# Windowed attention, convolution, batch norm and convolution stacks on 96x96 images

A Trainium2 kernel in raw Bass, and a series of changes to it. Each change is traced through the code, then its result is given.

The kernel runs in stages (load, group norm, window attention, convolution, batch norm, convolution stacks). Each stage programs the engines that it uses separately and orders them with counted semaphores. The attention stage steps over quads of windows: the scalar engine normalises into `xn`, the tensor engine projects into PSUM banks 0 to 2, gpsimd and the vector engine rotate and scale, and ring slots are freed by counts such as `qk` and `v`. The stack stage works on strips of four tiles of 384 columns. The tensor engine's `mix`, `dense` and `fold` fill `ps_a`, `ps_f` and the five banks of `acc(k)`, while the scalar and vector engines evacuate them, keep old rows in rings and signal per tile or per strip.

## The inputs

The reference program's inputs, by name, type and shape:

~~~text
x: float32 [4, 96, 96, 128]
L0_conv_W_qkv: float32 [128, 384]
L0_conv_b_qkv: float32 [384]
L0_conv_W_proj: float32 [128, 128]
L0_conv_b_proj: float32 [128]
L1_conv_w: float32 [3, 3, 4, 128]
L1_conv_b: float32 [128]
L1_conv_gamma: float32 [128]
L1_conv_beta: float32 [128]
L2_conv_w1: float32 [1, 1, 128, 32]
L2_conv_b1: float32 [1, 1, 1, 32]
L2_conv_w2: float32 [3, 3, 128, 32]
L2_conv_b2: float32 [1, 1, 1, 32]
L2_conv_w3: float32 [1, 1, 128, 1]
L2_conv_b3: float32 [1, 1, 1, 1]
L3_conv_w1: float32 [1, 1, 128, 32]
L3_conv_b1: float32 [1, 1, 1, 32]
L3_conv_w2: float32 [3, 3, 128, 32]
L3_conv_b2: float32 [1, 1, 1, 32]
L3_conv_w3: float32 [1, 1, 128, 1]
L3_conv_b3: float32 [1, 1, 1, 1]
~~~

## The kernel

This version passes the check below. Parts that the changes do not touch are left out, as marked.

~~~python
from contextlib import ExitStack
import numpy as np
import concourse.bass as bass
from concourse import mybir
F32 = mybir.dt.float32
F32R = mybir.dt.float32r
ALU = mybir.AluOpType
ACT = mybir.ActivationFunctionType
AX = mybir.AxisListType
P = 128
SIDE = 96
IMG = SIDE * SIDE
BANK = 512
HEADS, HD, WIN = 8, 16, 64
QUAD = 4 * WIN
ROW_STEPS = SIDE // 16
STEPS = ROW_STEPS * ROW_STEPS
ROLL = 4
FAR = 3.0e38
TR = 4
TILE = TR * SIDE
TILES = IMG // TILE
PITCH = SIDE + 2
C_ID, C_GAVG = 0, 128
C_SAME, C_OWN, C_END = 256, 352, 592
T_CQ, T_SQ, T_CK, T_SK, T_LIM, T_END = 0, 64, 128, 192, 256, 320
# ... lines 27 to 50 left out
def wait(eng, sem, n):
    if not isinstance(n, int) or n > 0:
        eng.wait_ge(sem, n)
# ... lines 54 to 60 left out
class Shared:
    def __init__(self, nc, ctx, images):
# ... lines 63 to 69 left out
        self.psum = ctx.enter_context(nc.psum_tensor("banks", [P, 8, BANK], F32))
        self.bank = [self.psum[:, i, :] for i in range(8)]
    def sb(self, ctx, name, shape, dt=F32):
        return ctx.enter_context(self.nc.sbuf_tensor(name, shape, dt))
    def sem(self, name):
        self.sems.append(self.nc.alloc_semaphore(name=name))
        return self.sems[-1]
# ... lines 77 to 80 left out
def is_prologue(q):
    return isinstance(q, int) and q < 2
def split_product(nc, out, w_hi, w_lo, x_hi, x_lo, start=True, stop=True):
    nc.tensor.matmul(out, w_hi, x_hi, start=start, stop=False)
    nc.tensor.matmul(out, w_hi, x_lo, start=False, stop=False)
    return nc.tensor.matmul(out, w_lo, x_hi, start=False, stop=stop)
def as_f32(ap):
    return ap.bitcast(F32)
LOAD_T = 8
LOAD_RING = 3
CHUNKS = 2 * LOAD_RING
def load_stage(sh, x_dram, const_dram):
    nc = sh.nc
    rounds = sh.tokens // (LOAD_RING * LOAD_T * P)
    with ExitStack() as ctx:
# ... lines 96 to 102 left out
        def _(sp):
            sp.dma_start(sh.const[:, :], const_dram).then_inc(const_in, 16)
            with sp.Fori(0, rounds) as g:
                for i in range(LOAD_RING):
                    sp.wait_ge(turned, g * CHUNKS + 2 * i + 2)
                    sp.dma_start(raw[:, i], x_v[:, i, :, bass.ds(g, 1), :].rearrange("p t g c -> p (t g) c"))\
                        .then_inc(raw_in[i], 16)
        @block.tensor
        def _(pe):
            pe.sem_inc(turned, CHUNKS)
            pe.wait_ge(const_in, 16)
            with pe.Fori(0, rounds) as g:
                for n in range(CHUNKS):
                    i, half = n // 2, n % 2
                    if half == 0:
                        pe.wait_ge(raw_in[i], g * 16 + 16)
                    pe.wait_ge(kept, g * CHUNKS + n + 1)
                    for t in range(4):
                        last = nc.tensor.transpose(
                            sh.bank[n][:, t * P:(t + 1) * P], raw[:, i, 4 * half + t, :],
                            sh.const[:, C_ID:C_ID + P])
                    last.then_inc(turned, 1)
        @block.scalar
        def _(act):
            act.sem_inc(kept, CHUNKS)
            with act.Fori(0, rounds) as g:
                for n in range(CHUNKS):
                    chunk = g * CHUNKS + n
                    act.wait_ge(turned, chunk + 1 + CHUNKS)
                    nc.scalar.activation(sh.x[:, bass.ds(chunk * BANK, BANK)], sh.bank[n][:, :],
                                         ACT.Copy).then_inc(kept, 1)
        @block.vector
        def _(dve):
            with dve.Fori(0, rounds) as g:
                for n in range(CHUNKS):
                    chunk = g * CHUNKS + n
                    dve.wait_ge(kept, chunk + 1 + CHUNKS)
                    nc.vector.bn_stats(sh.stats[:, bass.ds(chunk * 6, 6)],
                                       sh.x[:, bass.ds(chunk * BANK, BANK)]).then_inc(counted, 1)
def rsqrt_steps(nc, link, act_sqrt, out, v, t1, t2, eps):
    link(nc.vector.tensor_scalar(t1, v, eps, None, ALU.add))
# ... lines 144 to 149 left out
def group_norm_stage(sh, tag, chunks, centre_only=False):
    nc, B = sh.nc, sh.images
    with ExitStack() as ctx:
# ... lines 153 to 160 left out
        def _(pe):
            pe.wait_ge(to_average, 1)
            nc.tensor.matmul(mean_ps, gavg, t3[:, :], start=True, stop=True).then_inc(averaged, 1)
            pe.wait_ge(to_average, 2)
            nc.tensor.matmul(var_ps, gavg, t2[:, :], start=True, stop=True).then_inc(averaged, 1)
        @block.scalar
        def _(act):
            act.wait_ge(asked, 1)
            nc.scalar.activation(t2[:, :], t1[:, :], ACT.Sqrt).then_inc(rooted, 1)
        @block.vector
        def _(dve):
            link = Chain(dve, chain)
            for b in range(B):
                link(nc.vector.bn_aggr(agg[:, b, :], sh.stats[:, b * chunks * 6:(b + 1) * chunks * 6]))
            nc.vector.tensor_copy(t3[:, :], agg[:, :, 0]).then_inc(to_average, 1)
            dve.wait_ge(averaged, 1)
            link(nc.vector.tensor_copy(sh.gshift[:, 0:B], mean_ps))
            link(nc.vector.tensor_tensor(t1[:, :], t3[:, :], sh.gshift[:, 0:B], ALU.subtract))
            link(nc.vector.tensor_tensor(t1[:, :], t1[:, :], t1[:, :], ALU.mult))
            nc.vector.tensor_tensor(t2[:, :], t1[:, :], agg[:, :, 1], ALU.add).then_inc(to_average, 1)
            dve.wait_ge(averaged, 2)
            def act_sqrt(out, v):
                dve.sem_inc(asked, 1)
                dve.wait_ge(rooted, 1)
            rsqrt_steps(nc, link, act_sqrt, sh.gscale[:, 0:B], var_ps, t1[:, :], t2[:, :], 1e-5)
            if centre_only:
                link(nc.vector.tensor_scalar(sh.gshift[:, 0:B], sh.gshift[:, 0:B], -1.0, None, ALU.mult))
            else:
                link(nc.vector.scalar_tensor_tensor(sh.gshift[:, 0:B], sh.gshift[:, 0:B], -1.0,
                                                    sh.gscale[:, 0:B], ALU.mult, ALU.mult))
# ... lines 191 to 203 left out
            return (self.b - 1) * TILES + ((ROW_STEPS - 1) * 4 + 1 + i) % TILES
        return self.b * TILES + (self.r - 1) * 4 + 1 + i
def attention_stage(sh, w_dram, b_dram, tables_dram, x_rows):
    nc, B = sh.nc, sh.images
    with ExitStack() as ctx:
        w = sh.sb(ctx, "at_w", [P, 6 * P])
        tables = sh.sb(ctx, "at_tables", [P, T_END])
        bias = sh.sb(ctx, "at_bias", [P, 6])
        b_out = sh.sb(ctx, "at_b_out", [P, 1])
        w_v, w_p = w[:, 4 * P:5 * P], w[:, 5 * P:6 * P]
        xn = [sh.sb(ctx, f"at_xn{i}", [P, QUAD]) for i in range(2)]
        turn = [sh.sb(ctx, f"at_turn{i}", [P, QUAD]) for i in range(4)]
        q_r = [sh.sb(ctx, f"at_q{i}", [P, QUAD]) for i in range(2)]
        k_r = [sh.sb(ctx, f"at_k{i}", [P, QUAD]) for i in range(2)]
        k_bd = [sh.sb(ctx, f"at_k_bd{i}", [P, HEADS // 2, QUAD]) for i in range(2)]
        v_bd = [sh.sb(ctx, f"at_v_bd{i}", [P, 4, 4, 2 * HD]) for i in range(3)]
        prob = [[sh.sb(ctx, f"at_prob{i}{p}", [P, HEADS, WIN]) for p in range(2)] for i in range(2)]
        prob_t = [sh.sb(ctx, f"at_prob_t{p}", [P, 4, P]) for p in range(2)]
        top = [sh.sb(ctx, f"at_top{p}", [P, HEADS]) for p in range(2)]
        total = [sh.sb(ctx, f"at_total{p}", [P, HEADS]) for p in range(2)]
        inv = [[sh.sb(ctx, f"at_inv{i}{p}", [P, HEADS]) for p in range(2)] for i in range(2)]
        o_buf = [sh.sb(ctx, f"at_o{i}", [P, 16 * SIDE]) for i in range(2)]
        ps_q, ps_k, ps_s, ps_t, ps_p = sh.bank[0], sh.bank[1], sh.psum[:, 3:5, :], sh.bank[5:7], sh.bank[7]
        ps_v, ps_o = sh.bank[2][:, 0:QUAD], sh.bank[2][:, QUAD:2 * QUAD]
        s = {n: sh.sem(f"at_{n}") for n in (
            "w_in", "bv_done", "b_out", "zeroed", "xn", "v", "k",
            "qk", "k_turned", "q_kept", "q_turned",
            "q_r", "k_r", "v_bd", "scores", "limited", "top", "shifted", "exped", "summed", "inv",
            "normed", "turned", "copied", "pv", "o_buf", "projected", "added",
            "counted", "gathered")}
        kbd_in = [sh.sem(f"at_kbd_in{i}") for i in range(2)]
        last_step = B * STEPS + 2
        def all_steps(eng, prologue, step, tail):
            prologue()
            for b in range(B):
                for r in range(ROW_STEPS):
                    row = BlockRow(b, r)
                    for j in range(ROW_STEPS):
                        step(row.number * ROW_STEPS + j, j, row)
            tail(BlockRow(B, 0))
        block = ctx.enter_context(nc.Block())
        @block.sync
        def _(sp):
            sp.dma_start(w[:, :], w_dram).then_inc(s["w_in"], 16)
            sp.dma_start(bias[:, :], b_dram).then_inc(s["w_in"], 16)
            sp.dma_start(tables[:, :], tables_dram).then_inc(s["w_in"], 16)
            sp.wait_ge(s["zeroed"], 5)
            def spread(q, i):
                sp.wait_ge(s["k_r"], q + 1)
# ... lines 253 to 257 left out
            def prologue():
                spread(0, 0)
                spread(1, 1)
            def step(n, j, row):
                spread(n + 2, j % 2)
                at = row.r * ROW_STEPS + j - ROW_STEPS
                if row.b and at >= 0 and at % 2 == 0 and at // 2 < ROW_COPIES:
                    sp.wait_ge(s["added"], TILES * row.b + 1)
                    to, source = row_copy(sh, x_rows, row.b - 1, at // 2)
                    sp.dma_start(to, source).then_inc(s["gathered"], 16)
# ... lines 268 to 271 left out
        @block.gpsimd
        def _(pool):
            for i in range(3):
                pool.memset(v_bd[i][:, :, :, :], 0.0).then_inc(s["zeroed"], 1)
            for i in range(2):
                pool.memset(k_bd[i][:, :, :], 0.0).then_inc(s["zeroed"], 1)
            def rotate_k(q, i):
                pool.wait_ge(s["k_turned"], q + 1)
                if not is_prologue(q):
                    pool.wait_ge(kbd_in[i], (q - i) * 64)
                nc.gpsimd.tensor_tensor(k_r[i][:, :], turn[2][:, :], turn[3][:, :],
                                        ALU.add).then_inc(s["k_r"], 1)
            def rotate_q(q, i):
                pool.wait_ge(s["q_kept"], q + 1)
                for m, at in ((0, T_CQ), (1, T_SQ)):
                    grid = turn[m][:, :].rearrange("p (w n) -> p w n", w=4)
                    last = nc.gpsimd.tensor_tensor(
                        grid, grid, tables[:, at:at + WIN].unsqueeze(1).broadcast_to([P, 4, WIN]), ALU.mult)
                last.then_inc(s["q_turned"], 1)
                pool.wait_ge(s["q_turned"], q + 1)
                if not is_prologue(q):
                    pool.wait_ge(s["scores"], q - 1)
                nc.gpsimd.tensor_tensor(q_r[i][:, :], turn[0][:, :], turn[1][:, :],
                                        ALU.add).then_inc(s["q_r"], 1)
            def prologue():
                for q in range(2):
                    rotate_k(q, q)
                    rotate_q(q, q)
            def step(n, j, row):
                i = j % 2
                rotate_k(n + 2, i)
                for p in range(2):
                    pool.wait_ge(s["inv"], 2 * n + p + 1)
                    nc.gpsimd.tensor_tensor(
                        prob[i][p][:, :, :], prob[i][p][:, :, :],
                        inv[i][p][:, :].unsqueeze(2).broadcast_to([P, HEADS, WIN]),
                        ALU.mult).then_inc(s["normed"], 1)
                rotate_q(n + 2, i)
            all_steps(pool, prologue, step, lambda row: None)
        @block.scalar
        def _(act):
            act.wait_ge(s["w_in"], 48)
            act.wait_ge(s["zeroed"], 3)
            act.sem_inc(s["copied"], 2)
            act.sem_inc(s["o_buf"], 1)
            def normalise_x(q, i, image, col):
                wait(act, s["qk"], q - 1)
                wait(act, s["v"], q - 1)
                nc.scalar.activation(xn[i][:, :], sh.x[:, bass.ds(col, QUAD)], ACT.Identity,
                                     scale=sh.gscale[:, bass.ds(image, 1)],
                                     bias=sh.gshift[:, bass.ds(image, 1)]).then_inc(s["xn"], 1)
            def keep_v(q, k):
                act.wait_ge(s["v"], q + 1)
                if not is_prologue(q):
                    act.wait_ge(s["pv"], q - 1)
                for half in range(2):
                    rows = slice(WIN * half, WIN * (half + 1))
# ... lines 329 to 332 left out
            def keep_q(q):
                act.wait_ge(s["qk"], q + 1)
                wait(act, s["q_r"], q)
                for m in range(2):
                    last = nc.scalar.activation(turn[m][:, :], ps_q[:, m * QUAD:(m + 1) * QUAD],
                                                ACT.Identity, bias=bias[:, m:m + 1])
                last.then_inc(s["q_kept"], 1)
            def keep_o(n, half, j):
                act.wait_ge(s["pv"], n + 2)
                o = o_buf[half][:, :].rearrange("p (r e c f) -> p r e c f", e=2, c=SIDE // 2, f=2)
# ... lines 343 to 374 left out
            def turn_back(n, p):
                act.wait_ge(s["turned"], n * 2 + p + 5)
                act.wait_ge(s["pv"], n + 1)
                nc.scalar.activation(prob_t[p][:, :, :], ps_t[p][:, :].rearrange("p (h n) -> p h n", h=4),
                                     ACT.Copy).then_inc(s["copied"], 1)
            def tail(row):
                n = B * STEPS - 1
                for p in range(2):
                    turn_back(n, p)
                keep_o(n, 1, ROW_STEPS - 1)
            all_steps(act, prologue, step, tail)
        @block.vector
        def _(dve):
            dve.wait_ge(s["w_in"], 48)
            dve.wait_ge(s["bv_done"], 1)
            nc.vector.tensor_tensor(b_out[:, :], ps_p[:, 0:1], bias[:, 5:6], ALU.add).then_inc(s["b_out"], 1)
            dve.sem_inc(s["added"], 1)
            dve.sem_inc(s["shifted"], 2)
            def turn_k(q):
                dve.wait_ge(s["k"], q + 1)
                wait(dve, s["k_r"], q)
                for m, at in ((2, T_CK), (3, T_SK)):
                    table = tables[:, at:at + WIN].unsqueeze(1).broadcast_to([P, 4, WIN])
# ... lines 398 to 402 left out
            def step(n, j, row):
                i = j % 2
                dve.wait_ge(s["scores"], n + 1)
                for p in range(2):
# ... lines 407 to 418 left out
                    nc.vector.tensor_tensor(
                        out, src, top[p][:, :].rearrange("p (b h) -> p b h", b=2).unsqueeze(3).broadcast_to(split),
                        ALU.subtract).then_inc(s["shifted"], 1)
                turn_k(n + 2)
                if j >= 2 and not row.first:
# ... lines 424 to 429 left out
            def add_projection(row, i):
# ... lines 431 to 436 left out
                dve.wait_ge(s["added"], p + 2)
                nc.vector.bn_stats(sh.stats[:, bass.ds(t * 6, 6)], xt).then_inc(s["counted"], 1)
            def tail(row):
                for i in range(4):
                    add_projection(row, i)
            def prologue():
                turn_k(0)
                turn_k(1)
            all_steps(dve, prologue, step, tail)
        @block.tensor
        def _(pe):
            pe.wait_ge(s["w_in"], 48)
            nc.tensor.matmul(ps_p[:, 0:1], w_p, bias[:, 4:5], start=True, stop=True).then_inc(s["bv_done"], 1)
            pe.sem_inc(s["turned"], 4)
            pe.sem_inc(s["pv"], 1)
            pe.sem_inc(s["projected"], 1)
            pe.wait_ge(s["b_out"], 1)
            def project_in(q, i):
                pe.wait_ge(s["xn"], q + 1)
                wait(pe, s["k_turned"], q)
                wait(pe, s["q_kept"], q)
                for m in (2, 3, 0, 1):
                    out = (ps_q, ps_k)[m // 2][:, m % 2 * QUAD:(m % 2 + 1) * QUAD]
                    for half in range(2):
                        part = slice(P // 2 * half, P // 2 * (half + 1))
                        last = nc.tensor.matmul(out[part, :], w[:, m * P + P // 2 * half:m * P + P // 2 * (half + 1)],
                                                xn[i][:, :], start=True, stop=True)
                    if m % 2:
                        last.then_inc(s["k" if m == 3 else "qk"], 1)
            def project_v(q, i):
                pe.wait_ge(s["xn"], q + 1)
                wait(pe, s["v_bd"], q)
                if not is_prologue(q):
                    pe.wait_ge(s["o_buf"], q - 1)
# ... lines 471 to 517 left out
            def project(row, i):
                pe.wait_ge(s["o_buf"], row.number * ROW_STEPS + 1)
                pe.wait_ge(s["added"], row.number * 4 - 3 + i)
                nc.tensor.matmul(ps_p[:, 0:TILE], w_p, o_buf[1 - row.half][:, i * TILE:(i + 1) * TILE],
                                 start=True, stop=True).then_inc(s["projected"], 1)
            def step(n, j, row):
                score(n, j % 2)
# ... lines 525 to 539 left out
FIT = 6
SPAN = FIT + 2
CB = 16
BLOCKS_C = P // CB
GROUPS = SIDE // FIT
HALF = GROUPS // 2
ROW_AT = (0, 1, 7, 2, 3, 4, 5, 6)
OUT_P = FIT * CB
C1_BANKS = 6
C1_RING = 3
ROW_COPIES = SPAN + 2
# ... lines 551 to 558 left out
def conv1_stage(sh, w_dram, b_dram, x_rows, y_dram):
# ... lines 560 to 563 left out
    with ExitStack() as ctx:
# ... lines 565 to 587 left out
        def _(sp):
            sp.dma_start(w, w_dram).then_inc(s["w_in"], 16)
            sp.dma_start(bias[:, :], b_dram).then_inc(s["b_in"], 16)
            def load(u):
                if u >= units:
                    return
                b, cb = where(u)
                if u >= 2:
                    sp.wait_ge(s["lo"], 2 * (u - 1))
                if u == (B - 1) * BLOCKS_C:
                    sp.wait_ge(s["gathered"], 16 * ROW_COPIES)
# ... lines 599 to 614 left out
        @block.gpsimd
        def _(pool):
            nc.gpsimd.memset(as_f32(ring_hi[:, :, :, :]), 0.0)
            nc.gpsimd.memset(as_f32(ring_lo[:, :, :, :]), 0.0).then_inc(s["zeroed"], 1)
            pool.wait_ge(s["zeroed"], 1)
            pool.wait_ge(s["tables"], 1)
            for u in range(units):
                pool.wait_ge(x_in[u % 2], 16 * (u // 2 + 1))
                for n, (r, g) in enumerate(((0, 0), (SPAN - 1, GROUPS - 1))):
                    part = slice(CB * ROW_AT.index(r), CB * (ROW_AT.index(r) + 1))
                    wait(pool, s["padded"], 2 * u + n)
                    nc.gpsimd.tensor_copy(raw[part, u % 2, g, :], mean[part, column(u)].broadcast_to([CB, SIDE]))\
                        .then_inc(s["padded"], 1)
# ... lines 628 to 703 left out
        def _(pe):
            pe.wait_ge(s["picked"], 1)
            for out, src in ((mean_ps, sh.gshift), (scale_ps, sh.gscale)):
                for cb in range(BLOCKS_C):
                    last = nc.tensor.matmul(out[:, cb * B:(cb + 1) * B],
                                            pick[:, cb].rearrange("p r c -> p (r c)"), src[:, 0:B],
                                            start=True, stop=True)
            last.then_inc(s["spread"], 1)
            for t in range(tiles):
                h, u = t // 2, t // 4
                b, cb = where(u)
                if b == 0:
                    pe.wait_ge(s["w_lo"], cb + 1)
                pe.wait_ge(s["hi"], h + 1)
                pe.wait_ge(s["lo"], h + 1)
                wait(pe, s["y_kept"], t - C1_BANKS + 1)
                out = sh.bank[t % C1_BANKS][0:OUT_P, 0:TILE].rearrange("p (g c) -> p g c", c=SIDE)
                for dx in range(3):
                    at = (slice(None), h % C1_RING, slice(t % 2 * 4, t % 2 * 4 + 4), slice(dx, dx + SIDE))
                    last = split_product(nc, out, w_hi[:, cb, dx, :], w_lo[:, cb, dx, :], ring_hi[at], ring_lo[at],
                                         start=dx == 0, stop=dx == 2)
                last.then_inc(s["conv"], 1)
APPLY_G = GROUPS // 2
def batch_norm_stage(sh, gb_dram, y_dram, x_dram):
# ... lines 728 to 733 left out
    with ExitStack() as ctx:
# ... lines 735 to 756 left out
        def _(sp):
            sp.dma_start(gb[:, :], gb_dram).then_inc(s["gb_in"], 16)
            def load(m):
                if m < halves:
                    g = m % 2 * APPLY_G
                    sp.dma_start(y[:, m % 3], y_dram[m // 2, :, :, g:g + APPLY_G, :]).then_inc(y_in[m % 3], 16)
            for m in range(3):
                load(m)
            for m in range(halves):
                added(sp, m)
                at = slice(m * rows * SIDE, (m + 1) * rows * SIDE)
                sp.dma_start(x_dram[:, at], sh.x[:, at]).then_inc(s["stored"], 16)
                load(m + 3)
            sp.wait_ge(s["stored"], 16 * halves)
        @block.tensor
        def _(pe):
            pe.wait_ge(s["chain"], BLOCKS_C + 1)
            nc.tensor.matmul(mean_ps, sh.const[0:OUT_P, C_SAME:C_SAME + OUT_P], mean[:, :], start=True,
                             stop=True).then_inc(s["averaged"], 1)
            pe.wait_ge(s["chain"], BLOCKS_C + 5)
            for cb in range(BLOCKS_C):
                at = C_OWN + P - CB - CB * cb
                last = nc.tensor.matmul(total_ps, sh.const[0:OUT_P, at:at + P], both[:, cb, :],
                                        start=cb == 0, stop=cb == BLOCKS_C - 1)
            last.then_inc(s["averaged"], 1)
        @block.gpsimd
        def _(pool):
            for n in range(chunks):
                if by_pool(n):
                    pool.wait_ge(s["relu"], n + 1)
                    nc.gpsimd.tensor_tensor(rows_of(n), rows_of(n), y[:, n // FIT % 3, n % FIT, :, :], ALU.add)\
                        .then_inc(s["by_pool"], 1)
        @block.scalar
        def _(act):
            act.wait_ge(s["asked"], 1)
            nc.scalar.activation(t2[:, :], t1[:, :], ACT.Sqrt).then_inc(s["rooted"], 1)
            act.wait_ge(s["ready"], 1)
            for n in range(chunks):
                m = n // FIT
                act.wait_ge(y_in[m % 3], 16 * (m // 3 + 1))
                yt = y[:, m % 3, n % FIT, :, :]
                nc.scalar.activation(yt, yt, ACT.Relu, scale=scale[:, 0:1], bias=shift[:, 0:1]).then_inc(s["relu"], 1)
        @block.vector
        def _(dve):
# ... lines 801 to 817 left out
            link(nc.vector.tensor_tensor(t1[:, :], total[:, 0:1], scale[:, :], ALU.mult))
            nc.vector.tensor_tensor(shift[:, :], gb[:, 1:2], t1[:, :], ALU.subtract).then_inc(s["ready"], 1)
            for n in range(chunks):
                if not by_pool(n):
# ... lines 822 to 824 left out
                if n % FIT == FIT - 1:
                    m = n // FIT
                    added(dve, m)
                    for t in range(m * per_half, (m + 1) * per_half):
                        nc.vector.bn_stats(sh.stats[:, t * 6:(t + 1) * 6],
                                           sh.x[:, t * TILE:(t + 1) * TILE]).then_inc(s["counted"], 1)
W_1, W_1B, W_B1, W_B2, W_3R, W_3C, W_B3, W_SMALL = 0, 32, 160, 161, 162, 290, 291, 292
W_E, W_D, W_END = W_SMALL, W_SMALL + 9 * 32, W_SMALL + 9 * 32 + 9 * P
STRIP_T = 4
STRIP = STRIP_T * TILE
STRIP_ROWS = STRIP_T * TR
IMG_STRIPS = TILES // STRIP_T
BLOCKS = 4
Z_BANKS = 5
X_RING = 9
A_RING = 3
GROUP_RING = 3 * STRIP_T
OLD_RING = (2, 3, 4)
R_RING = (5, 3, 3, 2)
ROWS_RING = 2
TURN_LAG = 22
TILE_LEAD = 5
TAPS = [(dy, dx) for dy in (0, -1, 1) for dx in range(3)]
def block_rows(i):
    return slice(32 * i, 32 * (i + 1))
def stack_stage(sh, tag, w_dram, x_dram, out_dram=None):
# ... lines 851 to 853 left out
    with ExitStack() as ctx:
        def sb(name, shape, dt=F32):
            return sh.sb(ctx, f"{tag}_{name}", shape, dt)
# ... lines 857 to 875 left out
        with ExitStack() as prep:
# ... lines 877 to 883 left out
            def _(sp):
                sp.dma_start(w[:, :], w_dram[:, 0:W_SMALL]).then_inc(s["w_in"], 16)
                sp.dma_start(taps[:, :], w_dram[:, W_SMALL:W_END]).then_inc(s["taps_in"], 16)
            @block.tensor
            def _(pe):
                pe.wait_ge(s["w_in"], 16)
                nc.tensor.transpose(sh.bank[0][0:32, 0:P], w[:, W_1:W_1 + 32],
                                    sh.const[:, C_ID:C_ID + P]).then_inc(s["pe_chain"], 1)
                for i in range(3):
                    pe.wait_ge(s["chain"], 2 + 2 * i)
                    nc.tensor.matmul(sh.bank[1 + i][0:32, 0:P + 1], w[0:32, W_1B + 32 * i:W_1B + 32 * (i + 1)],
                                     dm[:, i, :], start=True, stop=True).then_inc(s["pe_chain"], 1)
                pe.wait_ge(s["chain"], 8)
                for i in range(4):
                    last = nc.tensor.transpose(sh.bank[4][:, 32 * i:32 * (i + 1)], dm[:, i, 0:P],
                                               sh.const[0:32, C_ID:C_ID + 32])
                last.then_inc(s["pe_chain"], 1)
                pe.wait_ge(s["chain"], 13)
                nc.tensor.matmul(bias_ps, m1[:, :], sh.gshift[:, 0:sh.images], start=True,
                                 stop=True).then_inc(s["pe_chain"], 1)
            @block.vector
            def _(dve):
                link = Chain(dve, s["chain"])
                dve.wait_ge(s["w_in"], 16)
                dve.wait_ge(s["pe_chain"], 1)
                link(nc.vector.tensor_copy(dm[:, 0, 0:P], sh.bank[0][0:32, 0:P]))
# ... lines 910 to 936 left out
                link(nc.vector.reduce_sum(c3[:, :], d2[:, :], AX.X))
                link(nc.vector.tensor_scalar(scale1[:, :], sh.gscale[:, 0:sh.images], 1.0, None, ALU.add))
                link(nc.vector.tensor_scalar(shift3[:, :], sh.gshift[:, 0:sh.images], c3[:, 0:1], None, ALU.add))
                link(nc.vector.tensor_copy(b2[:, :], w[:, W_B2:W_B2 + 1]))
                link(nc.vector.memset(zero[:, :], 0.0))
        x = sb("x", [P, X_RING, STRIP])
        a = sb("a", [P, A_RING, STRIP_ROWS + 2, PITCH])
        old = [sb(f"old{q}", [P, OLD_RING[q], TILE]) for q in range(3)]
        above, below = ([sb(f"{n}{i}", [P, GROUP_RING, PITCH]) for i in range(3)] for n in ("above", "below"))
        r = [sb(f"r{q}", [P, R_RING[q], TILE]) for q in range(BLOCKS)]
        rows = sb("rows", [P, ROWS_RING, STRIP_ROWS, SIDE])
        ps_z, ps_a, ps_f, ps_out = sh.bank[0:Z_BANKS], sh.bank[5][:, 0:TILE], sh.bank[6][:, 0:TILE], sh.bank[7][:, 0:TILE]
        result = sh.stats[:, 0:TILE]
        inner = slice(1, 1 + SIDE)
        def grid(ap):
            return ap.rearrange("p (g c) -> p g c", c=SIDE)
        def acc(k):
            return ps_z[k % Z_BANKS][:, 0:TILE]
        def first(k):
            return k % IMG_STRIPS == 0
        def final(k):
            return k % IMG_STRIPS == IMG_STRIPS - 1
        def image(k):
            return slice(k // IMG_STRIPS, k // IMG_STRIPS + 1)
        def x_tile(t):
            return x[:, t // STRIP_T % X_RING, t % STRIP_T * TILE:(t % STRIP_T + 1) * TILE]
        def groups(k):
            base = STRIP_T * k % GROUP_RING
            return slice(base, base + STRIP_T)
        def pieces(g0, g1, by):
# ... lines 967 to 972 left out
            return out
        def has(k):
            return 0 <= k < strips
        def has_tile(t):
            return 0 <= t < tiles
        steps = range(-2, strips + 6)
        block = ctx.enter_context(nc.Block())
        @block.sync
        def _(sp):
            def load(k):
                if has(k):
                    if k >= X_RING:
                        sp.wait_ge(x_out[(k - X_RING) % 2], 16 * ((k - X_RING) // 2 + 1))
                    wait(sp, s["s1"], STRIP_T * (k - 3) + 1)
                    sp.dma_start(x[:, k % X_RING, :], x_dram[:, k * STRIP:(k + 1) * STRIP]).then_inc(x_in[k % 3], 16)
            def turn(k, q):
                if has(k):
                    sp.wait_ge(relu[q], k + 1)
                    if k >= ROWS_RING:
                        sp.wait_ge(s["f"], STRIP_T * (k - ROWS_RING + 1))
                    for i in range(BLOCKS):
                        sp.dma_start(rows[block_rows(q), k % ROWS_RING, i::TR, :],
                                     grid(r[q][block_rows(i), k % R_RING[q], :])).then_inc(rows_in[q][k % 2], 16)
            def store(k):
                if has(k):
# ... lines 998 to 1018 left out
        def _(pool):
            nc.gpsimd.memset(a[:], 0.0).then_inc(s["a_zeroed"], 1)
            pool.wait_ge(s["a_zeroed"], 1)
            def scale_x(t):
                if has_tile(t):
                    pool.wait_ge(s["s1"], t + 1)
                    at = image(t // STRIP_T)
                    nc.gpsimd.tensor_scalar(x_tile(t), x_tile(t), scale1[:, at], shift3[:, at], ALU.mult,
                                            ALU.add).then_inc(s["x_scaled"], 1)
            def halo(k, row, of, src, edge_of_image, signal):
                wait(pool, s["z"], k - A_RING + 1)
                out = a[:, k % A_RING, row, :]
                if edge_of_image:
                    nc.gpsimd.memset(out, 0.0).then_inc(s[signal], 1)
                else:
                    nc.gpsimd.tensor_copy(out, a[:, of % A_RING, src, :]).then_inc(s[signal], 1)
            for k in steps:
                for p in range(STRIP_T):
                    if p == 0 and has(k):
                        if not final(k):
                            pool.wait_ge(s["a"], STRIP_T * (k + 1) + 1)
                        halo(k, STRIP_ROWS + 1, k + 1, 1, final(k), "bottom")
                    scale_x(STRIP_T * k + p + TILE_LEAD)
                    if p == 3 and has(k + 2):
                        pool.wait_ge(s["a"], STRIP_T * (k + 2))
                        halo(k + 2, 0, k + 1, STRIP_ROWS, first(k + 2), "top")
        @block.scalar
        def _(act):
            act.wait_ge(s["a_zeroed"], 1)
            act.wait_ge(s["grids_zeroed"], 1)
            def keep_a(t):
                if not has_tile(t):
                    return
                k, at = t // STRIP_T, t % STRIP_T * TR
                act.wait_ge(s["s1"], t + 1)
                if t % STRIP_T == 0 and k >= A_RING:
                    act.wait_ge(s["z"], k - A_RING + 1)
                    act.wait_ge(s["top"], k - A_RING + 2)
                    act.wait_ge(old_kept[2], k - A_RING + 1)
                nc.scalar.activation(a[:, k % A_RING, 1 + at:1 + at + TR, inner], grid(ps_a), ACT.Relu,
                                     bias=bias1[:, image(k)]).then_inc(s["a"], 1)
            def keep_r(k, q):
                if has(k):
                    if q < 3:
                        act.wait_ge(delta[q], k + 1)
                    else:
                        act.wait_ge(conv[2], k + 1)
# ... lines 1066 to 1068 left out
                    nc.scalar.activation(r[q][:, k % R_RING[q], :], acc(k), ACT.Relu,
                                         bias=b2[:, 0:1]).then_inc(relu[q], 1)
            def spread(k, i):
                if not has(k):
                    return
                act.wait_ge(delta[i], k + 1)
                wait(act, conv[i], k - 1)
                nc.scalar.activation(above[i][0:96, groups(k), inner], below[i][0:96, groups(k), inner], ACT.Copy)\
                    .then_inc(lower[i], 1)
# ... lines 1078 to 1098 left out
        def _(dve):
# ... lines 1100 to 1105 left out
            def update(u):
                if not has_tile(u):
                    return
                dve.wait_ge(s["f"], u + 1)
                dve.wait_ge(s["x_scaled"], u + 1)
                if out_dram is None:
                    xt = x_tile(u)
                    nc.vector.tensor_tensor(xt, xt, ps_f, ALU.add).then_inc(s["updated"], 1)
                    dve.wait_ge(s["updated"], u + 1)
                    nc.vector.bn_stats(sh.stats[:, u * 6:(u + 1) * 6], xt).then_inc(s["counted"], 1)
                else:
                    wait(dve, s["out_turned"], u)
                    nc.vector.tensor_tensor(result, x_tile(u), ps_f, ALU.add).then_inc(s["updated"], 1)
            def keep_out(u):
                if out_dram is not None and has_tile(u):
                    dve.wait_ge(s["out_turned"], u + 1)
                    nc.vector.tensor_copy(x_tile(u), ps_out).then_inc(s["out_kept"], 1)
            def keep_old(k, q, parts):
                if not has(k):
                    return
                dve.wait_ge(s["a"], STRIP_T * (k + 1))
                wait(dve, delta[q], k - OLD_RING[q] + 1)
                for i in parts:
                    last = nc.vector.tensor_copy(grid(old[q][block_rows(i), k % OLD_RING[q], :]),
                                                 a[block_rows(q), k % A_RING, 1 + i:1 + i + 3 * TR + 1:TR, inner])
                if parts[-1] == BLOCKS - 1:
                    last.then_inc(old_kept[q], 1)
            def find_delta(k, i):
                if not has(k):
                    return
                if i:
                    dve.wait_ge(conv[i - 1], k + 1)
                else:
                    dve.wait_ge(s["z"], k + 1)
                wait(dve, conv[i], k - 2)
                dve.wait_ge(old_kept[i], k + 1)
                nc.vector.scalar_tensor_tensor(below[i][:, groups(k), inner], grid(acc(k)), b2[:, 0:1],
                                               grid(old[i][:, k % OLD_RING[i], :]), ALU.add, ALU.subtract)\
                    .then_inc(delta[i], 1)
            def shift_below(k, i):
                if not has(k):
                    return
                dve.wait_ge(lower[i], k + 1)
                for to, at in pieces(STRIP_T * k + int(first(k)), STRIP_T * (k + 1), -1):
                    last = nc.vector.tensor_copy(below[i][0:32, to, inner], above[i][0:32, at, inner])
                if final(k):
                    last = nc.vector.tensor_copy(below[i][0:32, groups(k).stop - 1, inner], zero[0:32, :])
                last.then_inc(shifted[i], 1)
            for k in steps:
                at = STRIP_T * k - TURN_LAG
                find_delta(k - 2, 1)
                keep_old(k, 0, (0, 1))
                shift_below(k - 2, 1)
                keep_old(k, 0, (2, 3))
                update(at)
                keep_out(at - 1)
                keep_old(k, 1, (0, 1))
                update(at + 1)
                keep_out(at)
                find_delta(k - 3, 2)
                keep_old(k, 1, (2, 3))
                shift_below(k - 3, 2)
                update(at + 2)
                keep_out(at + 1)
                keep_old(k, 2, (0, 1))
                find_delta(k, 0)
                keep_old(k, 2, (2, 3))
                shift_below(k, 0)
                update(at + 3)
                keep_out(at + 2)
        @block.tensor
        def _(pe):
            pe.wait_ge(s["taps_in"], 16)
            def dense(k, part):
                if not has(k):
                    return
                if part == 0:
                    pe.wait_ge(s["a"], STRIP_T * (k + 1))
                    if k >= Z_BANKS:
                        pe.wait_ge(relu[3], k - Z_BANKS + 1)
                if part == 1:
                    pe.wait_ge(s["top"], k + 1)
                if part == 2:
                    pe.wait_ge(s["bottom"], k + 1)
                for dy, dx in TAPS[3 * part:3 * part + 3]:
                    for c in range(BLOCKS):
                        rows_ = slice(1 + c + dy, 1 + c + dy + 3 * TR + 1, TR)
                        last = nc.tensor.matmul(grid(acc(k)[block_rows(c), :]), e[:, dy + 1, dx, :],
                                                a[:, k % A_RING, rows_, dx:dx + SIDE], start=(dy, dx) == TAPS[0],
                                                stop=(dy, dx) == TAPS[-1], skip_group_check=True)
                if part == 2:
                    last.then_inc(s["z"], 1)
            def fold(k, i):
                if not has(k):
                    return
                pe.wait_ge(upper[i], k + 1)
                pe.wait_ge(shifted[i], k + 1 if final(k) else k + 2)
                pe.wait_ge(relu[i], k + 1)
                for dx in range(3):
                    for part, of in ((slice(0, 64), above), (slice(64, 128), below)):
                        last = nc.tensor.matmul(grid(acc(k)[part, :]), d[:, i, dx, part],
                                                of[i][:, groups(k), dx:dx + SIDE], start=False, stop=dx == 2,
                                                skip_group_check=True)
                last.then_inc(conv[i], 1)
            def mix(at):
                u = at - TURN_LAG - 1
                if out_dram is not None and has_tile(u):
                    pe.wait_ge(s["updated"], u + 1)
                    wait(pe, s["out_kept"], u)
                    for q in range(TILE // P):
                        last = nc.tensor.transpose(ps_out[:, q * P:(q + 1) * P], result[:, q * P:(q + 1) * P],
                                                   sh.const[:, C_ID:C_ID + P])
                    last.then_inc(s["out_turned"], 1)
                t = at + TILE_LEAD
                if has_tile(t):
                    k = t // STRIP_T
                    if t % STRIP_T == 0:
                        pe.wait_ge(x_in[k % 3], 16 * (k // 3 + 1))
                    wait(pe, s["a"], t)
                    nc.tensor.matmul(ps_a, m1_b[:, t // TILES, :], x_tile(t), start=True, stop=True)\
                        .then_inc(s["s1"], 1)
                u = at - TURN_LAG
                if has_tile(u):
                    k, i = u // STRIP_T, u % STRIP_T * TR
                    if i == 0:
                        for q in range(BLOCKS):
                            pe.wait_ge(rows_in[q][k % 2], 64 * (k // 2 + 1))
                    wait(pe, s["updated"], u)
                    nc.tensor.matmul(grid(ps_f), m3[:, :], rows[:, k % ROWS_RING, i:i + TR, :], start=True,
                                     stop=True).then_inc(s["f"], 1)
            for k in steps:
                at = STRIP_T * k
                dense(k, 0)
                fold(k - 2, 0)
                mix(at)
                dense(k, 1)
# ... lines 1242 to 1247 left out
def program(nc, x, const, at_w, at_b, at_tables, c1_w, c1_b, bn, w2, w3, out):
    images = x.shape[0] // IMG
    with ExitStack() as ctx:
        sh = Shared(nc, ctx, images)
        y = nc.dram_tensor("y", [images, P, FIT, GROUPS, SIDE], F32, kind="Internal").ap()
        x_rows = nc.dram_tensor("x_rows", [images, SPAN, P, GROUPS, SIDE], F32, kind="Internal").ap()
        x_mid = nc.dram_tensor("x_mid", [P, sh.tokens], F32, kind="Internal").ap()
# ... lines 1255 to 1288 left out
def pack_stack(w1, b1, w2, b2, w3, b3):
# ... lines 1290 to 1294 left out
    out[:, W_B2] = np.tile(b2.reshape(32), 4)
# ... lines 1296 to 1300 left out
def kernel(**inputs):
# ... lines 1302 to 1313 left out
    arrays = {
# ... lines 1315 to 1320 left out
        "c1_b": np.tile(np.asarray(inputs["L1_conv_b"]).reshape(BLOCKS_C, CB).T, (FIT, 1)),
# ... lines 1322 to 1327 left out
    args = [nc.dram_tensor(k, v.shape, F32, kind="ExternalInput").ap() for k, v in arrays.items()]
    args.append(nc.dram_tensor("out", arrays["in_x"].shape, F32, kind="ExternalOutput").ap())
# ... lines 1330 to 1333 left out
~~~

## The check

Each version is built for the chip and then run in the instruction-level simulator with its race detector on. The run must end, and the outputs must be finite and agree with the reference within bounds. A version can fail by a data race (a PSUM bank conflict among them), a semaphore race, a deadlock, NaN or inf, wrong values, a read of memory that it has not written, or a refusal by the build. The simulator fills memory that was never written with NaN and refuses most reads of bytes that still belong to an earlier tile.

## Change 1, to the kernel above

This one passes the check and is taken as given; a later change starts from it.

~~~diff
--- before.py
+++ after.py
@@ -207,11 +207,15 @@
     nc, B = sh.nc, sh.images
     with ExitStack() as ctx:
         w = sh.sb(ctx, "at_w", [P, 6 * P])
+        w_hi = sh.sb(ctx, "at_w_hi", [P, 4 * P], F32R)
+        w_lo = sh.sb(ctx, "at_w_lo", [P, 4 * P], F32R)
         tables = sh.sb(ctx, "at_tables", [P, T_END])
         bias = sh.sb(ctx, "at_bias", [P, 6])
         b_out = sh.sb(ctx, "at_b_out", [P, 1])
         w_v, w_p = w[:, 4 * P:5 * P], w[:, 5 * P:6 * P]
         xn = [sh.sb(ctx, f"at_xn{i}", [P, QUAD]) for i in range(2)]
+        xn_hi = [sh.sb(ctx, f"at_xn_hi{i}", [P, QUAD], F32R) for i in range(2)]
+        xn_lo = [sh.sb(ctx, f"at_xn_lo{i}", [P, QUAD], F32R) for i in range(2)]
         turn = [sh.sb(ctx, f"at_turn{i}", [P, QUAD]) for i in range(4)]
         q_r = [sh.sb(ctx, f"at_q{i}", [P, QUAD]) for i in range(2)]
         k_r = [sh.sb(ctx, f"at_k{i}", [P, QUAD]) for i in range(2)]
@@ -226,7 +230,7 @@
         ps_q, ps_k, ps_s, ps_t, ps_p = sh.bank[0], sh.bank[1], sh.psum[:, 3:5, :], sh.bank[5:7], sh.bank[7]
         ps_v, ps_o = sh.bank[2][:, 0:QUAD], sh.bank[2][:, QUAD:2 * QUAD]
         s = {n: sh.sem(f"at_{n}") for n in (
-            "w_in", "bv_done", "b_out", "zeroed", "xn", "v", "k",
+            "w_in", "w_hi", "w_lo", "bv_done", "b_out", "zeroed", "xn", "xn_hi", "xn_lo", "v", "k",
             "qk", "k_turned", "q_kept", "q_turned",
             "q_r", "k_r", "v_bd", "scores", "limited", "top", "shifted", "exped", "summed", "inv",
             "normed", "turned", "copied", "pv", "o_buf", "projected", "added",
@@ -275,6 +279,11 @@
                 pool.memset(v_bd[i][:, :, :, :], 0.0).then_inc(s["zeroed"], 1)
             for i in range(2):
                 pool.memset(k_bd[i][:, :, :], 0.0).then_inc(s["zeroed"], 1)
+            def split_x(q, i):
+                pool.wait_ge(s["xn"], q + 1)
+                pool.wait_ge(s["xn_hi"], q + 1)
+                nc.gpsimd.tensor_tensor(xn_lo[i][:, :], xn[i][:, :], as_f32(xn_hi[i][:, :]),
+                                        ALU.subtract).then_inc(s["xn_lo"], 1)
             def rotate_k(q, i):
                 pool.wait_ge(s["k_turned"], q + 1)
                 if not is_prologue(q):
@@ -295,8 +304,10 @@
                                         ALU.add).then_inc(s["q_r"], 1)
             def prologue():
                 for q in range(2):
+                    split_x(q, q)
                     rotate_k(q, q)
                     rotate_q(q, q)
+                split_x(2, 0)
             def step(n, j, row):
                 i = j % 2
                 rotate_k(n + 2, i)
@@ -306,20 +317,23 @@
                         prob[i][p][:, :, :], prob[i][p][:, :, :],
                         inv[i][p][:, :].unsqueeze(2).broadcast_to([P, HEADS, WIN]),
                         ALU.mult).then_inc(s["normed"], 1)
+                split_x(n + 3, 1 - i)
                 rotate_q(n + 2, i)
             all_steps(pool, prologue, step, lambda row: None)
         @block.scalar
         def _(act):
             act.wait_ge(s["w_in"], 48)
+            nc.scalar.activation(w_hi[:, :], w[:, 0:4 * P], ACT.Copy).then_inc(s["w_hi"], 1)
             act.wait_ge(s["zeroed"], 3)
             act.sem_inc(s["copied"], 2)
             act.sem_inc(s["o_buf"], 1)
             def normalise_x(q, i, image, col):
                 wait(act, s["qk"], q - 1)
                 wait(act, s["v"], q - 1)
-                nc.scalar.activation(xn[i][:, :], sh.x[:, bass.ds(col, QUAD)], ACT.Identity,
-                                     scale=sh.gscale[:, bass.ds(image, 1)],
-                                     bias=sh.gshift[:, bass.ds(image, 1)]).then_inc(s["xn"], 1)
+                for out, signal in ((xn_hi, "xn_hi"), (xn, "xn")):
+                    nc.scalar.activation(out[i][:, :], sh.x[:, bass.ds(col, QUAD)], ACT.Identity,
+                                         scale=sh.gscale[:, bass.ds(image, 1)],
+                                         bias=sh.gshift[:, bass.ds(image, 1)]).then_inc(s[signal], 1)
             def keep_v(q, k):
                 act.wait_ge(s["v"], q + 1)
                 if not is_prologue(q):
@@ -385,7 +399,9 @@
             all_steps(act, prologue, step, tail)
         @block.vector
         def _(dve):
-            dve.wait_ge(s["w_in"], 48)
+            dve.wait_ge(s["w_hi"], 1)
+            nc.vector.tensor_tensor(w_lo[:, :], w[:, 0:4 * P], as_f32(w_hi[:, :]),
+                                    ALU.subtract).then_inc(s["w_lo"], 1)
             dve.wait_ge(s["bv_done"], 1)
             nc.vector.tensor_tensor(b_out[:, :], ps_p[:, 0:1], bias[:, 5:6], ALU.add).then_inc(s["b_out"], 1)
             dve.sem_inc(s["added"], 1)
@@ -450,9 +466,11 @@
             pe.sem_inc(s["turned"], 4)
             pe.sem_inc(s["pv"], 1)
             pe.sem_inc(s["projected"], 1)
+            pe.wait_ge(s["w_lo"], 1)
             pe.wait_ge(s["b_out"], 1)
             def project_in(q, i):
-                pe.wait_ge(s["xn"], q + 1)
+                pe.wait_ge(s["xn_hi"], q + 1)
+                pe.wait_ge(s["xn_lo"], q + 1)
                 wait(pe, s["k_turned"], q)
                 wait(pe, s["q_kept"], q)
                 for m in (2, 3, 0, 1):
@@ -1222,8 +1240,10 @@
                     if t % STRIP_T == 0:
                         pe.wait_ge(x_in[k % 3], 16 * (k // 3 + 1))
                     wait(pe, s["a"], t)
-                    nc.tensor.matmul(ps_a, m1_b[:, t // TILES, :], x_tile(t), start=True, stop=True)\
-                        .then_inc(s["s1"], 1)
+                    for c in range(BLOCKS):
+                        last = nc.tensor.matmul(ps_a[block_rows(c), :], m1_b[:, t // TILES, block_rows(c)], x_tile(t),
+                                                start=True, stop=True)
+                    last.then_inc(s["s1"], 1)
                 u = at - TURN_LAG
                 if has_tile(u):
                     k, i = u // STRIP_T, u % STRIP_T * TR
@@ -1231,8 +1251,10 @@
                         for q in range(BLOCKS):
                             pe.wait_ge(rows_in[q][k % 2], 64 * (k // 2 + 1))
                     wait(pe, s["updated"], u)
-                    nc.tensor.matmul(grid(ps_f), m3[:, :], rows[:, k % ROWS_RING, i:i + TR, :], start=True,
-                                     stop=True).then_inc(s["f"], 1)
+                    for c in range(BLOCKS):
+                        last = nc.tensor.matmul(grid(ps_f[block_rows(c), :]), m3[:, block_rows(c)],
+                                                rows[:, k % ROWS_RING, i:i + TR, :], start=True, stop=True)
+                    last.then_inc(s["f"], 1)
             for k in steps:
                 at = STRIP_T * k
                 dense(k, 0)
~~~

## Change 2, to the kernel above

~~~diff
--- before.py
+++ after.py
@@ -1222,8 +1222,10 @@
                     if t % STRIP_T == 0:
                         pe.wait_ge(x_in[k % 3], 16 * (k // 3 + 1))
                     wait(pe, s["a"], t)
-                    nc.tensor.matmul(ps_a, m1_b[:, t // TILES, :], x_tile(t), start=True, stop=True)\
-                        .then_inc(s["s1"], 1)
+                    for c in range(BLOCKS):
+                        last = nc.tensor.matmul(ps_a[block_rows(c), :], m1_b[:, t // TILES, block_rows(c)], x_tile(t),
+                                                start=True, stop=True)
+                    last.then_inc(s["s1"], 1)
                 u = at - TURN_LAG
                 if has_tile(u):
                     k, i = u // STRIP_T, u % STRIP_T * TR
@@ -1231,8 +1233,10 @@
                         for q in range(BLOCKS):
                             pe.wait_ge(rows_in[q][k % 2], 64 * (k // 2 + 1))
                     wait(pe, s["updated"], u)
-                    nc.tensor.matmul(grid(ps_f), m3[:, :], rows[:, k % ROWS_RING, i:i + TR, :], start=True,
-                                     stop=True).then_inc(s["f"], 1)
+                    for c in range(BLOCKS):
+                        last = nc.tensor.matmul(grid(ps_f[block_rows(c), :]), m3[:, block_rows(c)],
+                                                rows[:, k % ROWS_RING, i:i + TR, :], start=True, stop=True)
+                    last.then_inc(s["f"], 1)
             for k in steps:
                 at = STRIP_T * k
                 dense(k, 0)
~~~

In `mix`, the matmuls into `ps_a` and `ps_f` are each replaced by four matmuls, one per 32-row output block, with the semaphore increment on the last. Two things are to be checked: whether each `start=True` leaves the blocks already written to `ps_a` and `ps_f` intact, and whether the single increment of `s1` or `f` stands for all four blocks.

`ps_a` is `sh.bank[5][:, 0:TILE]` and `ps_f` the same 384 columns of bank 6. `block_rows(c)` is rows 32c to 32c + 31, one quadrant. By the Trainium skill's page "PSUM — Partial Sum Buffer", a starting matmul on trn2 clears written bits, not data, and only in its bank over the quadrants it writes. Block `c` therefore leaves the other three alone. Output row p is column p of the stationary operand times the moving one, so `m1_b[:, t // TILES, block_rows(c)]` and `m3[:, block_rows(c)]` give each row its former value.

`last` is the matmul of c = 3, and matmuls complete in program order, so its increment follows all four. Counts stay one per tile: `keep_a` and `scale_x` wait for `s1` at t + 1, `update` for `f` at u + 1. `wait(pe, s["a"], t)` and `wait(pe, s["updated"], u)` stand ahead of the loops, so the previous tile has been read before any block is overwritten.

Verdict: it passes the check.

Result: the version passed the check.

## Change 3, on top of change 2

~~~diff
--- before.py
+++ after.py
@@ -1202,8 +1202,8 @@
                 pe.wait_ge(shifted[i], k + 1 if final(k) else k + 2)
                 pe.wait_ge(relu[i], k + 1)
                 for dx in range(3):
-                    for part, of in ((slice(0, 64), above), (slice(64, 128), below)):
-                        last = nc.tensor.matmul(grid(acc(k)[part, :]), d[:, i, dx, part],
+                    for c, of in enumerate((above, above, below, below)):
+                        last = nc.tensor.matmul(grid(acc(k)[block_rows(c), :]), d[:, i, dx, block_rows(c)],
                                                 of[i][:, groups(k), dx:dx + SIDE], start=False, stop=dx == 2,
                                                 skip_group_check=True)
                 last.then_inc(conv[i], 1)
~~~

In `fold`, the two 64-row matmuls per `dx` become four 32-row matmuls, taking `above` for the first two blocks and `below` for the last two. Two things are to be checked: whether each block of `acc(k)` gets the same columns of `d` and the same source as before, and whether `start=False` adds onto what `dense` left in every block.

`enumerate((above, above, below, below))` pairs c = 0 and 1 with `above`, c = 2 and 3 with `below`. Rows 0-31 and 32-63 are the former `slice(0, 64)`, and rows 64-95 and 96-127 the former `slice(64, 128)`. Each matmul takes `d[:, i, dx, block_rows(c)]` against the whole of `of[i][:, groups(k), dx:dx + SIDE]`, so output row p is still column p of `d` times the same source over 128 partitions.

`dense` writes every block `c` for nine taps, 4 x 96 = 384 columns each time, with `start` only at `TAPS[0]`. Written bits go by quadrant and column, so all 384 are set in each of the four quadrants. `find_delta` and `keep_r` read `acc(k)` from the vector and scalar engines, which never change those bits. With `start=False` each block therefore adds. Bank `k % Z_BANKS` starts afresh only after `relu[3]` counts strip k, and `keep_r(k, 3)` waits for `conv[2]`. `last` is dx = 2, c = 3, so `conv[i]` follows every block.

Verdict: it passes the check.

Result: the version passed the check.

## Change 4, on top of change 1

~~~diff
--- before.py
+++ after.py
@@ -475,10 +475,9 @@
                 wait(pe, s["q_kept"], q)
                 for m in (2, 3, 0, 1):
                     out = (ps_q, ps_k)[m // 2][:, m % 2 * QUAD:(m % 2 + 1) * QUAD]
-                    for half in range(2):
-                        part = slice(P // 2 * half, P // 2 * (half + 1))
-                        last = nc.tensor.matmul(out[part, :], w[:, m * P + P // 2 * half:m * P + P // 2 * (half + 1)],
-                                                xn[i][:, :], start=True, stop=True)
+                    cols = slice(m * P, (m + 1) * P)
+                    last = split_product(nc, out, w_hi[:, cols], w_lo[:, cols], xn_hi[i][:, :],
+                                         xn_lo[i][:, :])
                     if m % 2:
                         last.then_inc(s["k" if m == 3 else "qk"], 1)
             def project_v(q, i):
@@ -1220,8 +1219,8 @@
                 pe.wait_ge(shifted[i], k + 1 if final(k) else k + 2)
                 pe.wait_ge(relu[i], k + 1)
                 for dx in range(3):
-                    for part, of in ((slice(0, 64), above), (slice(64, 128), below)):
-                        last = nc.tensor.matmul(grid(acc(k)[part, :]), d[:, i, dx, part],
+                    for c, of in enumerate((above, above, below, below)):
+                        last = nc.tensor.matmul(grid(acc(k)[block_rows(c), :]), d[:, i, dx, block_rows(c)],
                                                 of[i][:, groups(k), dx:dx + SIDE], start=False, stop=dx == 2,
                                                 skip_group_check=True)
                 last.then_inc(conv[i], 1)
~~~

The change makes `project_in` compute full-width outputs through `split_product` from `w_hi`, `w_lo`, `xn_hi` and `xn_lo`, and makes `fold` issue four 32-row matmuls per `dx`. Two things are to be checked: whether those four operands are complete before `project_in` reads them and kept until it finishes, and whether each block in `fold` accumulates onto the right rows of `acc(k)` from the right source.

The vector engine waits for `w_hi` at 1 before the subtract that raises `w_lo`, so `pe.wait_ge(s["w_lo"], 1)` covers both weights. `project_in(q, i)` waits for `xn_hi` and `xn_lo` at q + 1. The slot's next writer, `normalise_x` for q + 2, waits for `qk` at q + 1. That count comes from the third matmul of m = 1, the last in `(2, 3, 0, 1)`, and matmuls complete in order. `split_x` for q + 2 waits for `xn` at q + 3, hence stands behind the same `qk` wait. All four operands are complete when read and kept until the end. A later `start=True` in the same bank clears bits, not the finished half's data.

In `fold`, rows 0-63 still come from `above` and rows 64-127 from `below`, each block with its own columns of `d`. `dense` wrote all 384 columns of every quadrant of `acc(k)`, which sets their written bits, so `start=False` adds. `conv[i]` rises on the last of the twelve matmuls.

Verdict: it passes the check.

Result: the version passed the check.

## Change 5, on top of change 4

~~~diff
--- before.py
+++ after.py
@@ -1042,6 +1042,15 @@
                     at = image(t // STRIP_T)
                     nc.gpsimd.tensor_scalar(x_tile(t), x_tile(t), scale1[:, at], shift3[:, at], ALU.mult,
                                             ALU.add).then_inc(s["x_scaled"], 1)
+            def keep_old(k, q):
+                if not has(k):
+                    return
+                pool.wait_ge(s["a"], STRIP_T * (k + 1))
+                wait(pool, delta[q], k - OLD_RING[q] + 1)
+                for i in range(BLOCKS):
+                    last = nc.gpsimd.tensor_copy(grid(old[q][block_rows(i), k % OLD_RING[q], :]),
+                                                 a[block_rows(q), k % A_RING, 1 + i:1 + i + 3 * TR + 1:TR, inner])
+                last.then_inc(old_kept[q], 1)
             def halo(k, row, of, src, edge_of_image, signal):
                 wait(pool, s["z"], k - A_RING + 1)
                 out = a[:, k % A_RING, row, :]
@@ -1056,6 +1065,8 @@
                             pool.wait_ge(s["a"], STRIP_T * (k + 1) + 1)
                         halo(k, STRIP_ROWS + 1, k + 1, 1, final(k), "bottom")
                     scale_x(STRIP_T * k + p + TILE_LEAD)
+                    if p < 3:
+                        keep_old(k, p)
                     if p == 3 and has(k + 2):
                         pool.wait_ge(s["a"], STRIP_T * (k + 2))
                         halo(k + 2, 0, k + 1, STRIP_ROWS, first(k + 2), "top")
@@ -1137,16 +1148,6 @@
                 if out_dram is not None and has_tile(u):
                     dve.wait_ge(s["out_turned"], u + 1)
                     nc.vector.tensor_copy(x_tile(u), ps_out).then_inc(s["out_kept"], 1)
-            def keep_old(k, q, parts):
-                if not has(k):
-                    return
-                dve.wait_ge(s["a"], STRIP_T * (k + 1))
-                wait(dve, delta[q], k - OLD_RING[q] + 1)
-                for i in parts:
-                    last = nc.vector.tensor_copy(grid(old[q][block_rows(i), k % OLD_RING[q], :]),
-                                                 a[block_rows(q), k % A_RING, 1 + i:1 + i + 3 * TR + 1:TR, inner])
-                if parts[-1] == BLOCKS - 1:
-                    last.then_inc(old_kept[q], 1)
             def find_delta(k, i):
                 if not has(k):
                     return
@@ -1171,22 +1172,16 @@
             for k in steps:
                 at = STRIP_T * k - TURN_LAG
                 find_delta(k - 2, 1)
-                keep_old(k, 0, (0, 1))
                 shift_below(k - 2, 1)
-                keep_old(k, 0, (2, 3))
                 update(at)
                 keep_out(at - 1)
-                keep_old(k, 1, (0, 1))
                 update(at + 1)
                 keep_out(at)
                 find_delta(k - 3, 2)
-                keep_old(k, 1, (2, 3))
                 shift_below(k - 3, 2)
                 update(at + 2)
                 keep_out(at + 1)
-                keep_old(k, 2, (0, 1))
                 find_delta(k, 0)
-                keep_old(k, 2, (2, 3))
                 shift_below(k, 0)
                 update(at + 3)
                 keep_out(at + 2)
~~~

The change moves `keep_old` from the vector engine to gpsimd, where strip `k` is copied for `q` 0 to 2 after successive `scale_x` calls. Two things are to be checked: whether gpsimd's waits on `a` and `delta[q]` close no cycle with `find_delta` waiting on `old_kept`, and whether `old_kept[2]` still tells `keep_a` that all reads of its slot of `a` are over.

`keep_old(k, q)` waits for `a` at 4(k + 1) and, with `OLD_RING = (2, 3, 4)`, for `delta[q]` at k - 1, k - 2 or k - 3. `find_delta` gives those for strips k - 2, k - 3 and k - 4, and each call waits on `old_kept` of its own strip. That pairing runs from older strips to newer. A Pool instruction completes when all eight Q7 cores report, and each core works in order, so `old_kept[2]` also follows the copies for `q` 0 and 1.

What decides is the copies' partitions. At k = 0, p = 0, `scale_x(5)` writes 128 partitions, core 2 writing 32-47. In `keep_old(0, 0)` the count 4 of `a` is already met and `delta[0]` at -1 is no wait. Copy i = 1 reads `a` on partitions 0-31, with cores 0 and 1, and writes `old[0]` on 32-63. By the Trainium skill's "GPSIMD Engine Reference", consecutive Pool instructions are no barrier between cores. Two cores can then write partitions 32-47 at once, unordered: a race, though the bytes differ.

Verdict: it fails with a data race.

Result: the version failed with a data race.

~~~text
RaceCondition: Serialization hazard (Pool instruction with Q7 core 2 writing SBUF partitions 32-47 then Pool instruction with Q7 core 0 writing SBUF partitions 32-47): the earlier instruction is Pool instruction #1122 and engine Pool is only synchronized with Pool instructions through #1112 when the current instruction issues; two Q7 cores both reading, or both writing, the same 16 SBUF partitions at the same time can corrupt data and hang the Pool engine (seen on trn2 hardware). Make the Pool engine wait for the earlier instruction's completion before it issues the current one.
Earlier instruction:
[cut]
~~~

## Change 6, to the kernel above

~~~diff
--- before.py
+++ after.py
@@ -940,6 +940,7 @@
                 link(nc.vector.tensor_copy(b2[:, :], w[:, W_B2:W_B2 + 1]))
                 link(nc.vector.memset(zero[:, :], 0.0))
         x = sb("x", [P, X_RING, STRIP])
+        x_hi, x_lo = ([sb(f"x_{n}{i}", [P, TILE], F32R) for i in range(2)] for n in ("hi", "lo"))
         a = sb("a", [P, A_RING, STRIP_ROWS + 2, PITCH])
         old = [sb(f"old{q}", [P, OLD_RING[q], TILE]) for q in range(3)]
         above, below = ([sb(f"{n}{i}", [P, GROUP_RING, PITCH]) for i in range(3)] for n in ("above", "below"))
@@ -983,7 +984,6 @@
                 if has(k):
                     if k >= X_RING:
                         sp.wait_ge(x_out[(k - X_RING) % 2], 16 * ((k - X_RING) // 2 + 1))
-                    wait(sp, s["s1"], STRIP_T * (k - 3) + 1)
                     sp.dma_start(x[:, k % X_RING, :], x_dram[:, k * STRIP:(k + 1) * STRIP]).then_inc(x_in[k % 3], 16)
             def turn(k, q):
                 if has(k):
~~~

The change allocates `x_hi` and `x_lo` in `stack_stage`, which nothing shown uses, and removes the wait on `s1` from `load`. Two things are to be checked: whether a count on `x_in[k % 3]` still identifies the load of strip `k` when later loads can be in flight, and whether the stage's buffers still fit in SBUF with the added tiles.

`load` signals strip k on `x_in[k % 3]`, so strips 0, 3 and 6 share `x_in[0]`. Each load adds 16, and `mix` waits for `16 * (k // 3 + 1)`, which is 16 for strip 0. The removed `wait(sp, s["s1"], STRIP_T * (k - 3) + 1)` held load 3 until `s1` reached 1, hence until `mix` had passed its wait for strip 0. The wait left in `load` begins at `k >= X_RING`, that is 9, so loads 3 and 6 carry none.

By the Trainium skill's page "DMA: Bandwidth & Descriptors", sixteen engines finish independently and each adds 1. Fifteen from load 0 and one from load 3 or 6 make 16 while eight partitions of `x[:, 0, :]` are missing. The count no longer identifies load 0: a semaphore race on `x_in[0]`.

The four added tiles take 4 x 384 x 4 = 6,144 bytes per partition beside 150,768 for the printed buffers from `x` to `rows`. At least about 208 KiB is usable, so some 56,000 bytes or more remain for the buffers that are not printed, and the size is not the likely break.

Verdict: it fails with a semaphore race.

Result: the version failed with a semaphore race.

~~~text
SemaphoreRace: PE (I-27346) waits for semaphore $142 l2_x_in0 >= 16, which can be met by SP (I-24020) (incremented it to 16) and also by SP (I-24026) (incremented it to 48): on hardware the wait may pass after either.
~~~

## Change 7, on top of change 4

~~~diff
--- before.py
+++ after.py
@@ -466,11 +466,9 @@
             pe.sem_inc(s["turned"], 4)
             pe.sem_inc(s["pv"], 1)
             pe.sem_inc(s["projected"], 1)
-            pe.wait_ge(s["w_lo"], 1)
             pe.wait_ge(s["b_out"], 1)
             def project_in(q, i):
-                pe.wait_ge(s["xn_hi"], q + 1)
-                pe.wait_ge(s["xn_lo"], q + 1)
+                pe.wait_ge(s["xn"], q + 1)
                 wait(pe, s["k_turned"], q)
                 wait(pe, s["q_kept"], q)
                 for m in (2, 3, 0, 1):
~~~

The change removes the tensor engine's wait on `w_lo` and replaces the waits of `project_in` on `xn_hi` and `xn_lo` by one on `xn`. Two things are to be checked: whether the wait on `b_out` guarantees that `w_lo` is complete before its first use, and whether the wait on `xn` guarantees that `xn_hi[i]` and `xn_lo[i]` are complete when `split_product` reads them.

On the vector queue, a strict FIFO, the subtract into `w_lo` stands first, then a wait on `bv_done`, then the add that raises `b_out`. `pe.wait_ge(s["b_out"], 1)` thus rests on an op issued behind the `w_lo` subtract, which itself waited for `w_hi`. The order is lost at the other place.

`normalise_x` issues the write of `xn_hi[i]` first and the write of `xn[i]`, which raises `xn`, second, both on the scalar queue. `xn_lo[i]` has another writer: `split_x` on gpsimd, which itself begins with `pool.wait_ge(s["xn"], q + 1)`. For q = 0 the step of `xn` to 1 releases gpsimd's subtract into `xn_lo[0]` and also `project_in`, whose waits on `k_turned` and `q_kept` at 0 emit nothing. The second matmul of `split_product` reads `xn_lo[0]`. The subtract marks that tile complete on `s["xn_lo"]`, and the tensor engine no longer waits for it. The matmul's read and gpsimd's write of `xn_lo[0]` are unordered, so it can read bytes not yet written: a data race.

Verdict: it fails with a data race.

Result: the version failed with a data race.

~~~text
RaceCondition: Single-core race (core 0)
WRITE(at_xn_lo0) without proper synchronization with prior op READ(at_xn_lo0) which is PE instruction #302, but this WRITE is only synchronized with PE instructions through #290.
Prior Instruction I-11518 :  PE Matmult out=[dt.float32@banks_set+256:[[4096, 128], [1, 256]]] in=[dt.float32r@at_xn_lo0_set:[[256, 128], [1, 256]], dt.float32r@at_w_hi_set+128:[[512, 128], [1, 128]]] start_tensor_calc=False stop_tensor_calc=False tile_size=(128, 128) tile_position=(0, 0) 
Current Instruction I-1960 :  PL TensorTensor wait:S[at_xn_hi]>=1 out=[dt.float32r@at_xn_lo0_set:[[256, 128], [1, 256]]] in=[dt.float32@at_xn0_set:[[256, 128], [1, 256]], dt.float32@at_xn_hi0_set:[[256, 128], [1, 256]]] op=AluOpType.subtract  update:S[at_xn_lo]++1
Prior Instruction Traceback:
  File 
~~~
